# A change to a kernel

A Trainium2 kernel in raw Bass. Each change is traced through the code before it is run; then its result is given, and at the end why.

## The inputs

From the reference program:

~~~python
kernel_name = 'mk_flamingo_gated_d2_seqx_r2_3e72f8'
~~~

The reference program's inputs, by name, type and shape:

~~~text
x: float32 [2, 2048, 512]
ctx_1024: float32 [2, 154, 512]
mask_BxSxS2_ik0: int32 [2, 2048, 154]
g_xattn: float32 [2]
g_ffn: float32 [2]
L0_xattn_wq_w: float32 [512, 512]
L0_xattn_wk_w: float32 [512, 512]
L0_xattn_wv_w: float32 [512, 512]
L0_xattn_dense_w: float32 [512, 512]
L0_xattn_wq_b: float32 [512]
L0_xattn_wk_b: float32 [512]
L0_xattn_wv_b: float32 [512]
L0_xattn_dense_b: float32 [512]
L0_ffn_W1: float32 [512, 2048]
L0_ffn_b1: float32 [2048]
L0_ffn_W2: float32 [2048, 512]
L0_ffn_b2: float32 [512]
L1_xattn_Wq: float32 [512, 512]
L1_xattn_bq: float32 [512]
L1_xattn_Wk: float32 [512, 512]
L1_xattn_bk: float32 [512]
L1_xattn_Wv: float32 [512, 512]
L1_xattn_bv: float32 [512]
L1_xattn_qn_scale: float32 [512]
L1_xattn_qn_bias: float32 [512]
L1_xattn_kn_scale: float32 [512]
L1_xattn_kn_bias: float32 [512]
L1_xattn_vn_scale: float32 [512]
L1_xattn_vn_bias: float32 [512]
L1_xattn_Wo: float32 [512, 512]
L1_xattn_bo: float32 [512]
L1_ffn_w1: float32 [512, 2048]
L1_ffn_b1: float32 [2048]
L1_ffn_w2: float32 [2048, 512]
L1_ffn_b2: float32 [512]
~~~

## The kernel

This version passes the check below. Parts that the changes do not touch are left out, as marked.

~~~python
import concourse.bass as bass
from concourse import mybir
from concourse.alu_op_type import AluOpType as ALU
from contextlib import ExitStack
from dataclasses import dataclass
import numpy as np
DT = mybir.dt
F32, F32R, BF16, F16, I32 = DT.float32, DT.float32r, DT.bfloat16, DT.float16, DT.int32
ACT = mybir.ActivationFunctionType
AX = mybir.AxisListType
B, S, D = 2, 2048, 512
KEYS, HEADS, DH = 154, 16, 32
INNER = 2048
P = 128
KT = D // P
MT = INNER // P
GH = P // DH
CHUNK = 512
QT = CHUNK // P
CPB = S // CHUNK
NCH = B * CPB
TAIL = KEYS - P
SLOT = 32
KPAD = P + SLOT
BIG = float(2.0 ** 100)
LN_EPS, HEAD_LN_EPS = 1e-5, 1e-6
ROUND_256 = float(1.5 * 2 ** 15)
ROUND_4 = float(1.5 * 2 ** 21)
HALF_STEP = 0.125
ROUND_IN = ROUND_256 + HALF_STEP
TO_GRID = ROUND_4 - ROUND_IN - HALF_STEP
ONES_COL = 31
def hi_lo_matmul(nc, out, lhs, rhs, first, last):
    passes = ((0, 0), (0, 1), (1, 0))
    for n, (a, b) in enumerate(passes):
        done = nc.tensor.matmul(out, lhs[a], rhs[b], start=first and n == 0,
                                stop=last and n == len(passes) - 1)
    return done
@dataclass
class Keys:
    hi: object
    lo: object
    bd: object
    tail_hi: object
    tail_lo: object
    v_main: object
    v_tail: object
class Named:
    def __init__(self, nc, ctx, prefix):
        self.nc, self.ctx, self.prefix, self.sems = nc, ctx, prefix, []
        ctx.callback(self.end)
    def end(self):
        self.nc.clear_and_free_semaphores(self.sems)
        self.nc.all_engine_barrier()
    def sb(self, name, shape, dt=F32):
        return self.ctx.enter_context(self.nc.sbuf_tensor(f"{self.prefix}_{name}", shape, dt))
    def ps(self, name, shape, dt=F32):
        return self.ctx.enter_context(self.nc.psum_tensor(f"{self.prefix}_{name}", shape, dt))
    def sem(self, name):
        self.sems.append(self.nc.alloc_semaphore(f"{self.prefix}_{name}"))
        return self.sems[-1]
def constants_phase(nc, ident, ident_bf, gates, ident_dram, gates_dram):
    with ExitStack() as ctx:
        n = Named(nc, ctx, "const")
        loaded, cast = n.sem("loaded"), n.sem("cast")
        block = ctx.enter_context(nc.Block())
        @block.sync
        def _(sp):
            sp.dma_start(ident[:, :], ident_dram).then_inc(loaded, 16)
            sp.dma_start(gates[:, :], gates_dram).then_inc(loaded, 16)
        @block.scalar
        def _(act):
            act.wait_ge(loaded, 32)
            nc.scalar.activation(gates[:, :], gates[:, :], ACT.Tanh).then_inc(cast, 1)
            nc.scalar.activation(ident_bf[:, :], ident[:, :], ACT.Copy).then_inc(cast, 1)
def context_phase(nc, pre, w, ident, norm, wq, wd, keys):
    with ExitStack() as ctx:
        n = Named(nc, ctx, pre + "ctx")
        names = ("ctx", "wk", "wv", "wq", "wd")
        stage = [n.sb(f"stage_{x}", [P, 4 * D]) for x in names]
        ctx_s = [n.sb(f"ctx_{x}", [P, 4 * D], F32R) for x in ("hi", "lo")]
        wk_s = [n.sb(f"wk_{x}", [P, 4 * D], F32R) for x in ("hi", "lo")]
        wv_s = [n.sb(f"wv_{x}", [P, 4 * D], F32R) for x in ("hi", "lo")]
        split = [ctx_s, wk_s, wv_s, wq, wd]
        ctx_v = [x[:, :].rearrange("p (b k c) -> p b k c", b=B, k=KT) for x in ctx_s]
        nat = n.sb("nat", [P, 8, D])
        k_all = n.sb("k_all", [P, B, KT, KPAD])
        row_bias = n.sb("row_bias", [P, 2, D])
        col = n.sb("col", [P, 2, KT])
        v_norm = n.sb("v_norm", [P, 2, D])
        stats = n.sb("stats", [P, 8, 6])
        mv = n.sb("mv", [P, 8, 2])
        rstd = n.sb("rstd", [P, 8])
        minus_half = n.sb("minus_half", [P, 1])
        ps = n.ps("ps", [P, 8, D])
        loaded = [n.sem(f"loaded_{x}") for x in names]
        small_loaded = n.sem("small_loaded")
        zeroed = n.sem("zeroed")
        hi_done, lo_done = n.sem("hi_done"), n.sem("lo_done")
        proj_done = n.sem("proj_done")
        bias_added = n.sem("bias_added")
        stats_done, mv_done = n.sem("stats_done"), n.sem("mv_done")
        half_set, eps_added, rstd_done = n.sem("half_set"), n.sem("eps_added"), n.sem("rstd_done")
        normed, scaled = n.sem("normed"), n.sem("scaled")
        v_ready, v_placed = n.sem("v_ready"), n.sem("v_placed")
        kT_done, k_shifted = n.sem("kT_done"), n.sem("k_shifted")
        k_scaled, k_hi, k_lo, bd_done = n.sem("k_scaled"), n.sem("k_hi"), n.sem("k_lo"), n.sem("bd_done")
        block = ctx.enter_context(nc.Block())
        rows = [slice(DH * j, DH * (j + 1)) for j in range(GH)]
        @block.sync
        def _(sp):
            for st, src, sem in zip(stage, (w["ctxT"], w["wk"], w["wv"], w["wq"], w["wd"]), loaded):
                if src is w["ctxT"]:
                    for b in range(B):
                        sp.dma_start(st[:, :].rearrange("p (b k c) -> p b k c", b=B, k=KT)[:, b],
                                     src[b].rearrange("(k p) c -> p k c", p=P)).then_inc(sem, 16)
                else:
                    sp.dma_start(st[:, :].rearrange("p (k c) -> p k c", k=KT),
                                 src.rearrange("(k p) c -> p k c", p=P)).then_inc(sem, 16)
            sp.dma_start(row_bias[:, 0, :], w["bk_rows"]).then_inc(small_loaded, 16)
            sp.dma_start(row_bias[:, 1, :], w["bv_rows"]).then_inc(small_loaded, 16)
            if norm:
                sp.dma_start(col[:, 0, :], w["k_scale"]).then_inc(small_loaded, 16)
                sp.dma_start(col[:, 1, :], w["k_bias"]).then_inc(small_loaded, 16)
                sp.dma_start(v_norm[:, 0, :], w["v_scale_rows"]).then_inc(small_loaded, 16)
                sp.dma_start(v_norm[:, 1, :], w["v_bias_rows"]).then_inc(small_loaded, 16)
        small = 96 if norm else 32
        @block.scalar
        def _(act):
            for i, (st, (hi, _)) in enumerate(zip(stage, split)):
                act.wait_ge(loaded[i], 32 if i == 0 else 16)
                nc.scalar.activation(hi[:, :], st[:, :], ACT.Copy).then_inc(hi_done, 1)
            if norm:
                act.wait_ge(small_loaded, small)
            for b in range(B):
                for t in range(KT):
                    act.wait_ge(kT_done, b * KT + t // 2 * 2 + 2)
                    src = ps[:, 2 * b + t // 2, (t % 2) * 256:(t % 2) * 256 + KPAD]
                    if norm:
                        nc.scalar.activation(k_all[:, b, t, :], src, ACT.Identity,
                                             scale=col[:, 0, t:t + 1],
                                             bias=col[:, 1, t:t + 1]).then_inc(k_shifted, 1)
                    else:
                        nc.scalar.activation(k_all[:, b, t, :], src, ACT.Copy).then_inc(k_shifted, 1)
            act.wait_ge(zeroed, 4)
            for b in range(B):
                act.wait_ge(k_scaled, b + 1)
                nc.scalar.activation(keys.hi[:, b, :, :], k_all[:, b, :, :], ACT.Copy).then_inc(k_hi, 1)
                act.wait_ge(k_hi, b + 1)
                for j in range(GH):
                    nc.scalar.activation(keys.bd[rows[j], b, :, j, :], k_all[rows[j], b, :, 0:KEYS],
                                         ACT.Copy).then_inc(bd_done, 1)
                    nc.scalar.activation(keys.tail_hi[rows[j], b, :, j, :],
                                         k_all[rows[j], b, :, P:KPAD], ACT.Copy).then_inc(bd_done, 1)
        @block.gpsimd
        def _(pool):
            nc.gpsimd.memset(keys.tail_hi[:, :, :, :, :].bitcast(F32), 0.0).then_inc(zeroed, 1)
            nc.gpsimd.memset(keys.tail_lo[:, :, :, :, :].bitcast(F32), 0.0).then_inc(zeroed, 1)
            nc.gpsimd.memset(keys.v_tail[:, :, :, :], 0.0).then_inc(zeroed, 1)
            nc.gpsimd.memset(keys.bd[:, :, :, :, :].bitcast(F32), 0.0).then_inc(zeroed, 1)
            if norm:
                nc.gpsimd.memset(minus_half[:, :], -0.5).then_inc(half_set, 1)
                pool.wait_ge(half_set, 1)
                for u in range(8):
                    pool.wait_ge(mv_done, u + 1)
                    nc.gpsimd.tensor_scalar(rstd[:, u:u + 1], mv[:, u, 1:2], HEAD_LN_EPS, None,
                                            ALU.add).then_inc(eps_added, 1)
                    pool.wait_ge(eps_added, u + 1)
                    nc.gpsimd.tensor_tensor(rstd[:, u:u + 1], rstd[:, u:u + 1], minus_half[:, :],
                                            ALU.pow).then_inc(rstd_done, 1)
        @block.vector
        def _(dve):
            for i, (st, (hi, lo)) in enumerate(zip(stage, split)):
                dve.wait_ge(hi_done, i + 1)
                nc.vector.tensor_tensor(lo[:, :], st[:, :], hi[:, :].bitcast(F32),
                                        ALU.subtract).then_inc(lo_done, 1)
            dve.wait_ge(small_loaded, small)
            for u in range(8):
                dve.wait_ge(proj_done, u + 1)
                nc.vector.tensor_tensor(nat[:, u, :], ps[:, u, :], row_bias[:, u // 4, :],
                                        ALU.add).then_inc(bias_added, 1)
                if norm:
                    dve.wait_ge(bias_added, u + 1)
                    nc.vector.bn_stats(stats[:, u, :], nat[:, u, :]).then_inc(stats_done, 1)
                    dve.wait_ge(stats_done, u + 1)
                    nc.vector.bn_aggr(mv[:, u, :], stats[:, u, :]).then_inc(mv_done, 1)
            if norm:
                for u in range(8):
                    dve.wait_ge(rstd_done, u + 1)
                    nc.vector.tensor_scalar(nat[:, u, :], nat[:, u, :], mv[:, u, 0:1],
                                            rstd[:, u:u + 1], ALU.subtract,
                                            ALU.mult).then_inc(normed, 1)
                for i in range(4):
                    dve.wait_ge(normed, 5 + i)
                    nc.vector.tensor_tensor(nat[:, 4 + i, :], nat[:, 4 + i, :], v_norm[:, 0, :],
                                            ALU.mult).then_inc(scaled, 1)
                    dve.wait_ge(scaled, i + 1)
                    nc.vector.tensor_tensor(nat[:, 4 + i, :], nat[:, 4 + i, :], v_norm[:, 1, :],
                                            ALU.add).then_inc(v_ready, 1)
            dve.wait_ge(zeroed, 4)
            for b in range(B):
                if norm:
                    dve.wait_ge(v_ready, 2 * b + 2)
                else:
                    dve.wait_ge(bias_added, 4 + 2 * b + 2)
                nc.vector.tensor_copy(keys.v_main[:, b, :], nat[:, 4 + 2 * b, :]).then_inc(v_placed, 1)
                for j in range(GH):
                    v = nat[rows[j], 5 + 2 * b, :].rearrange("p (t g d) -> p t g d", t=KT, g=GH)
                    nc.vector.tensor_copy(keys.v_tail[rows[j], b, :, DH * j:DH * (j + 1)], v[:, :, j, :])\
                        .then_inc(v_placed, 1)
            for b in range(B):
                dve.wait_ge(k_shifted, KT * (b + 1))
                nc.vector.tensor_scalar(k_all[:, b, :, :], k_all[:, b, :, :], float(DH) ** -0.5, None,
                                        ALU.mult).then_inc(k_scaled, 1)
            for b in range(B):
                dve.wait_ge(k_hi, b + 1)
                nc.vector.tensor_tensor(keys.lo[:, b, :, :], k_all[:, b, :, :],
                                        keys.hi[:, b, :, :].bitcast(F32), ALU.subtract).then_inc(k_lo, 1)
                for j in range(GH):
                    dve.wait_ge(bd_done, 2 * GH * b + 2 * j + 2)
                    nc.vector.tensor_tensor(keys.tail_lo[rows[j], b, :, j, :],
                                            k_all[rows[j], b, :, P:KPAD],
                                            keys.tail_hi[rows[j], b, :, j, :].bitcast(F32),
                                            ALU.subtract).then_inc(k_lo, 1)
        @block.tensor
        def _(pe):
            for kind, weights in ((0, wk_s), (1, wv_s)):
                pe.wait_ge(lo_done, 2 + kind)
                for i in range(4):
                    for k in range(KT):
                        lhs = [x[:, i // 2, k, (i % 2) * P:(i % 2 + 1) * P] for x in ctx_v]
                        rhs = [x[:, k * D:(k + 1) * D] for x in weights]
                        done = hi_lo_matmul(nc, ps[:, kind * 4 + i, :], lhs, rhs, k == 0, k == KT - 1)
                    done.then_inc(proj_done, 1)
            if norm:
                pe.wait_ge(normed, 4)
            pe.wait_ge(bias_added, 4)
            for b in range(B):
                for t in range(KT):
                    bank, at = 2 * b + t // 2, (t % 2) * 256
                    nc.tensor.transpose(ps[:, bank, at:at + P], nat[:, 2 * b, t * P:(t + 1) * P],
                                        ident[:, :])
                    nc.tensor.transpose(ps[:, bank, at + P:at + KPAD],
                                        nat[0:SLOT, 2 * b + 1, t * P:(t + 1) * P],
                                        ident[0:SLOT, 0:SLOT]).then_inc(kT_done, 1)
def attention_phase(nc, pre, w, ident, ident_bf, gate, norm, masked, wq, wd, keys, src, dst):
    with ExitStack() as ctx:
        n = Named(nc, ctx, pre + "att")
        pick = n.sb("pick", [P, 2 * KT, P], F32R)
        e_main = n.sb("e_main", [P, KT, DH])
        e_tail = n.sb("e_tail", [P, DH])
        gather = n.sb("gather", [P, HEADS])
# ... lines 253 to 256 left out
        xT = [n.sb(f"xT_{x}", [P, KT, CHUNK], F32R) for x in ("hi", "lo")]
        cT = xT
        QB = 1 if norm else 2
        qT = [[n.sb(f"qT{i}_{x}", [P, KT, CHUNK], F32R) for x in ("hi", "lo")] for i in range(QB)]
        p_main = n.sb("p_main", [P, 2, GH, CHUNK])
# ... lines 262 to 265 left out
        rs = n.sb("rs", [P, KT, QT, GH])
# ... lines 267 to 278 left out
        if masked:
            mask_in = n.sb("mask_in", [P, QT, KEYS], I32)
            maskT_in = n.sb("maskT_in", [P, 2, CHUNK], I32)
            mask_add = n.sb("mask_add", [P, QT, KEYS], BF16)
            maskT_add = n.sb("maskT_add", [P, 2, CHUNK], BF16)
        bank = [n.ps(f"bank{i}", [P, 512]) for i in range(2)]
        score = n.ps("score", [P, GH, 512])
        values = n.ps("values", [P, 512])
        sums = n.ps("sums", [P, 512])
        consts_in, x_loaded, mask_loaded = n.sem("consts_in"), n.sem("x_loaded"), n.sem("mask_loaded")
        xg_loaded = n.sem("xg_loaded")
        zeroed, ones_set = n.sem("zeroed"), n.sem("ones_set")
# ... lines 291 to 299 left out
        max_ps, max_done, neg_ps, neg_done = (n.sem(s) for s in
                                              ("max_ps", "max_done", "neg_ps", "neg_done"))
# ... lines 302 to 309 left out
        NM = KT * QT
# ... lines 311 to 315 left out
        def _(sp):
# ... lines 317 to 344 left out
            if masked:
# ... lines 346 to 348 left out
            if masked:
                load_masks(1)
            for it in range(NCH):
                if it + 2 < NCH:
                    load(it + 2)
                    if masked:
# ... lines 355 to 361 left out
        def _(pool):
            nc.gpsimd.memset(minus_half[:, :], -0.5).then_inc(zeroed, 1)
            nc.gpsimd.memset(eps[:, 0:QT], LN_EPS).then_inc(zeroed, 1)
            nc.gpsimd.memset(eps[:, QT:2 * QT], HEAD_LN_EPS).then_inc(zeroed, 1)
            nc.gpsimd.memset(maxes[:, :, :], 0.0).then_inc(zeroed, 1)
            pool.wait_ge(zeroed, 4)
            nc.gpsimd.memset(maxes[:, :, ONES_COL:ONES_COL + 1], -1.0).then_inc(ones_set, 1)
            def rstd_of(it, mv_done, eps_done, done, m, r, e):
# ... lines 370 to 372 left out
                nc.gpsimd.tensor_tensor(r[:, :], r[:, :], minus_half[:, :], ALU.pow)\
                    .then_inc(done, 1)
# ... lines 375 to 378 left out
            def add_gate_bias(it):
                pool.wait_ge(xg_loaded, 16 * it + 16)
                nc.gpsimd.tensor_tensor(xg[:, :, :], xg[:, :, :],
                                        gate_bias[:, :].unsqueeze(1).broadcast_to([P, QT, D]),
                                        ALU.add).then_inc(xg_done, 1)
            def widen(it, ts):
                pool.wait_ge(recip_done, it + 1)
                for t in ts:
                    if KT * it + t >= RB:
                        pool.wait_ge(rT_ps, KT * it + t - RB + 1)
                    nc.gpsimd.tensor_copy(
                        r_wide[:, t % RB, :, :].rearrange("p q (j d) -> p (q j) d", j=GH),
                        rs[:, t, :, :].rearrange("p q j -> p (q j)").unsqueeze(2)
                        .broadcast_to([P, QT * GH, DH])).then_inc(widened, 1)
# ... lines 393 to 413 left out
        def _(act):
            act.wait_ge(consts_in, n_consts)
            for h in range(2):
                nc.scalar.activation(pick[:, h * KT:(h + 1) * KT, :],
                                     p_main[:, 0, h, :].rearrange("p (t c) -> p t c", c=P), ACT.Copy)\
                    .then_inc(pick_done, 1)
            act.wait_ge(pick_done, 2)
            def xT_front(it, ks):
                for k in ks:
                    act.wait_ge(xT_ps, KT * it + k + 1)
                    nc.scalar.activation(xT[0][:, k, :], bank[k % 2][:, :], ACT.Copy)\
                        .then_inc(xT_hi, 1)
            def q_front(it, ts):
                for t in ts:
                    act.wait_ge(q_ps, KT * it + t + 1)
                    nc.scalar.activation(qT[it % QB][0][:, t, :], bank[t % 2][:, :], ACT.Identity,
                                         bias=q_col[:, 1, t:t + 1]).then_inc(q_hi, 1)
            def q_front_norm(it, ts):
                for t in ts:
# ... lines 433 to 439 left out
                    nc.scalar.activation(qT[0][0][:, t, :], q_full[:, t % 2, :], ACT.Copy)\
                        .then_inc(q_hi, 1)
            def neg_front(it):
                act.wait_ge(neg_ps, it + 1)
                nc.scalar.activation(negT[:, :], sums[:, :], ACT.Copy, scale=-1.0)\
                    .then_inc(neg_done, 1)
            def exps_tail(it):
                for t in range(KT):
# ... lines 448 to 450 left out
                    nc.scalar.activation(p_tail[:, t, :], score[:, t, :], ACT.Exp).then_inc(exp_done, 1)
            def exps_main(it, t):
                if KT * it + t >= 2:
                    act.wait_ge(p_used, KT * it + t - 1)
                for j in range(GH):
                    act.wait_ge(score_ps, NS * it + KT + GH * t + j + 1)
                    nc.scalar.activation(p_main[:, t % 2, j, :], score[:, j, :], ACT.Exp)\
                        .then_inc(exp_done, 1)
            def c_evict(it, t):
# ... lines 460 to 462 left out
                nc.scalar.activation(c_sb[:, it % 2, t, :], values[:, :], ACT.Copy).then_inc(c_out, 1)
            def s_evict(it):
# ... lines 465 to 467 left out
                nc.scalar.activation(s_sb[:, :], sums[:, :], ACT.Copy).then_inc(s_out, 1)
            def cT_back(it, ts):
                for t in ts:
                    act.wait_ge(c_normed, KT * it + t + 1)
                    nc.scalar.activation(cT[0][:, t, :], c_sb[:, it % 2, t, :], ACT.Copy)\
# ... lines 473 to 496 left out
                c_evict(it, 1)
                exps_main(it, 3)
                if it:
                    cT_back(it - 1, (0, 1))
                if more and norm:
                    q_front_norm(it + 1, (0, 1))
                c_evict(it, 2)
                if it:
                    cT_back(it - 1, (2, 3))
                c_evict(it, 3)
                if more and norm:
                    q_front_norm(it + 1, (2, 3))
                s_evict(it)
            cT_back(last, range(KT))
        @block.vector
        def _(dve):
            def norm_stats(it):
                dve.wait_ge(x_loaded, 16 * it + 16)
                for q in range(QT):
                    nc.vector.bn_stats(stats[:, q, :], x_in[:, q, :]).then_inc(x_stats, 1)
                dve.wait_ge(x_stats, QT * it + QT)
                nc.vector.memset(hold[:, :], 0.0)
                for q in range(QT):
                    nc.vector.bn_aggr(mv[:, q, :], stats[:, q, :]).then_inc(x_mv, 1)
            def norm_apply(it):
                dve.wait_ge(x_rstd, it + 1)
                for q in range(QT):
                    nc.vector.tensor_scalar(x_in[:, q, :], x_in[:, q, :], mv[:, q, 0:1],
                                            rstd[:, q:q + 1], ALU.subtract, ALU.mult)\
                        .then_inc(x_norm, 1)
# ... lines 527 to 533 stand in the diff
                if it:
                    dve.wait_ge(score_ps, NS * it)
                nc.vector.tensor_scalar(maskT_add[:, :, :], maskT_in[:, :, :], 0, -BIG,
                                        ALU.is_equal, ALU.mult).then_inc(maskT_done, 1)
            def xT_front(it):
                for k in range(KT):
                    dve.wait_ge(xT_hi, KT * it + k + 1)
                    nc.vector.tensor_tensor(xT[1][:, k, :], bank[k % 2][:, :],
                                            xT[0][:, k, :].bitcast(F32), ALU.subtract)\
                        .then_inc(xT_lo, 1)
            def q_front(it, ts):
                for t in ts:
                    hi, lo = qT[it % QB]
                    dve.wait_ge(q_hi, KT * it + t + 1)
                    nc.vector.scalar_tensor_tensor(lo[:, t, :], bank[t % 2][:, :],
                                                   q_col[:, 1, t:t + 1],
                                                   hi[:, t, :].bitcast(F32), ALU.add,
                                                   ALU.subtract).then_inc(q_lo, 1)
            def q_rows_front(it, qs):
                for q in qs:
                    dve.wait_ge(q_ps, QT * it + q + 1)
                    nc.vector.tensor_tensor(qn[:, q, :], bank[q % 2][:, :], q_rows[:, :], ALU.add)\
                        .then_inc(q_row, 1)
                    dve.wait_ge(q_row, QT * it + q + 1)
                    nc.vector.bn_stats(q_stats[:, q, :], qn[:, q, :]).then_inc(q_st, 1)
            def q_norm_stats(it):
                dve.wait_ge(q_st, QT * it + QT)
                nc.vector.memset(hold[:, :], 0.0)
                for q in range(QT):
                    nc.vector.bn_aggr(q_mv[:, q, :], q_stats[:, q, :]).then_inc(q_agg, 1)
            def q_norm_apply(it):
                dve.wait_ge(q_rs, it + 1)
                for q in range(QT):
                    nc.vector.tensor_scalar(qn[:, q, :], qn[:, q, :], q_mv[:, q, 0:1],
                                            q_rstd[:, q:q + 1], ALU.subtract, ALU.mult)\
                        .then_inc(q_norm, 1)
            def qT_front(it, ts):
                for t in ts:
                    dve.wait_ge(q_hi, KT * it + t + 1)
                    nc.vector.tensor_tensor(qT[0][1][:, t, :], q_full[:, t % 2, :],
                                            qT[0][0][:, t, :].bitcast(F32), ALU.subtract)\
# ... lines 575 to 581 stand in the diff
                nc.vector.tensor_reduce(to, heads, AX.X, ALU.max).then_inc(max_done, 1)
            def c_back(it, ts):
                for t in ts:
                    u = KT * it + t
                    c = c_sb[:, it % 2, t, :]
                    dve.wait_ge(rT_ps, u + 1)
                    nc.vector.tensor_tensor(c, c, bank[t % 2][:, :], ALU.mult).then_inc(c_normed, 1)
                    if t != ts[0]:
                        lo_of(it, t - 1)
                lo_of(it, ts[-1])
            def lo_of(it, t):
                dve.wait_ge(cT_hi, KT * it + t + 1)
                nc.vector.tensor_tensor(cT[1][:, t, :], c_sb[:, it % 2, t, :],
                                        cT[0][:, t, :].bitcast(F32), ALU.subtract).then_inc(cT_lo, 1)
            def recip_of(it):
                dve.wait_ge(sT_ps, it + 1)
                s = sums[:, 0:QT * HEADS].rearrange("p (q t j) -> p q t j", q=QT, t=KT)
                nc.vector.reciprocal(rs[:, :, :, :].rearrange("p t q j -> p q t j"), s)\
                    .then_inc(recip_done, 1)
            def y_back(it, q):
                if q == 0:
                    dve.wait_ge(xg_done, it + 1)
                dve.wait_ge(y_ps, QT * it + q + 1)
                nc.vector.scalar_tensor_tensor(xg[:, q, :], bank[q % 2][:, :], gate, xg[:, q, :],
                                               ALU.mult, ALU.add).then_inc(y_done, 1)
            dve.wait_ge(zeroed, 4)
            norm_stats(0)
            norm_apply(0)
            dve.wait_ge(consts_in, n_consts)
# ... lines 611 to 618 left out
            if masked:
# ... lines 620 to 625 left out
            for m in range(NM):
                max_of(0, m)
            for it in range(NCH):
# ... lines 629 to 633 left out
                if more:
                    for half in ((0, 1), (2, 3)):
                        if norm:
                            q_rows_front(it + 1, half)
                        else:
                            q_front(it + 1, half)
                        if ahead and not norm and half[0] == 0:
# ... lines 641 to 647 left out
                if more and masked:
# ... lines 649 to 659 left out
                for m in range(NM):
# ... lines 661 to 664 left out
                    if m == 3 and more and masked:
# ... lines 666 to 675 left out
        def _(pe):
            q_free = q_filled if norm else q_lo
            def xT_front(it, ks):
                pe.wait_ge(x_norm, QT * it + QT)
                for k in ks:
# ... lines 681 to 686 left out
                    for q in range(QT):
                        done = nc.tensor.transpose(bank[k % 2][:, q * P:(q + 1) * P],
                                                   x_in[:, q, k * P:(k + 1) * P], ident[:, :])
                    done.then_inc(xT_ps, 1)
            def q_front(it, ts):
                pe.wait_ge(xT_lo, KT * it + KT)
                for t in ts:
                    if t >= 2:
                        pe.wait_ge(q_row if norm else q_lo, KT * it + t - 1)
                    for k in range(KT):
                        if norm:
                            lhs = [x[:, k, t * P:(t + 1) * P] for x in xT]
                            rhs = [x[:, k * D:(k + 1) * D] for x in wq]
                        else:
                            lhs = [x[:, k * D + t * P:k * D + (t + 1) * P] for x in wq]
                            rhs = [x[:, k, :] for x in xT]
                        done = hi_lo_matmul(nc, bank[t % 2][:, :], lhs, rhs, k == 0, k == KT - 1)
                    done.then_inc(q_ps, 1)
            def qT_front(it, ts):
                pe.wait_ge(q_norm, QT * it + QT)
                for t in ts:
                    if t >= 2:
                        pe.wait_ge(q_filled, KT * it + t - 1)
                    if it >= 2:
                        pe.wait_ge(c_normed, KT * (it - 2) + t + 1)
                    for q in range(QT):
                        done = nc.tensor.transpose(bank[t % 2][:, q * P:(q + 1) * P],
                                                   qn[:, q, t * P:(t + 1) * P], ident[:, :])
                    done.then_inc(qT_ps, 1)
            def max_of(it, m):
                t, q, b = m // QT, m % QT, it // CPB
                if m == 0 and masked:
                    pe.wait_ge(mask_done, it + 1)
                if q == 0:
                    pe.wait_ge(q_hi, KT * it + t + 1)
                if m >= 2:
# ... lines 723 to 737 stand in the diff
                    pe.wait_ge(s_out, it)
                for q in range(QT):
                    done = nc.tensor.transpose(sums[:, q * P:(q + 1) * P], maxes[:, q, :], ident[:, :])
                done.then_inc(neg_ps, 1)
            def scores_tail(it):
                b = it // CPB
                hi, lo = qT[it % QB]
                pe.wait_ge(q_lo, KT * it + KT)
                if masked:
                    pe.wait_ge(maskT_done, it + 1)
                for t in range(KT):
                    if masked:
                        nc.tensor.matmul(score[:, t, :], ident_bf[:, :], maskT_add[:, 1, :],
                                         start=True, stop=False)
                    kt = [x[:, b, t].rearrange("p j k -> p (j k)") for x in (keys.tail_hi, keys.tail_lo)]
                    hi_lo_matmul(nc, score[:, t, :], kt, [hi[:, t, :], lo[:, t, :]], not masked, False)
            def scores_tail_max(it):
                pe.wait_ge(neg_done, it + 1)
                for t in range(KT):
                    nc.tensor.matmul(score[:, t, :], pick[:, KT + t, :], negT[:, :], start=False,
                                     stop=True).then_inc(score_ps, 1)
            def scores_main(it, t):
                b = it // CPB
                rows = [slice(DH * j, DH * (j + 1)) for j in range(GH)]
                q2 = qT[it % QB]
                k2 = (keys.hi, keys.lo)
                if masked:
                    for j in range(GH):
                        pe.wait_ge(exp_done, NS * it + GH * t + j + 1)
                        nc.tensor.matmul(score[:, j, :], ident_bf[:, :], maskT_add[:, 0, :],
                                         start=True, stop=False)
                for i, (a, c) in enumerate(((0, 0), (0, 1), (1, 0))):
                    for j in range(GH):
                        if i == 0 and not masked:
                            pe.wait_ge(exp_done, NS * it + GH * t + j + 1)
                        nc.tensor.matmul(score[:, j, :], k2[a][rows[j], b, t, 0:P], q2[c][rows[j], t, :],
                                         start=i == 0 and not masked, stop=False)
                for j in range(GH):
                    nc.tensor.matmul(score[:, j, :], pick[rows[j], t, :], negT[rows[j], :],
# ... lines 777 to 781 left out
            def values_part(it, b, t, part):
                if part == 0:
                    pe.wait_ge(exp_done, NS * it + KT + GH * (t + 1))
                    if KT * it + t:
                        pe.wait_ge(c_out, KT * it + t)
                    for j in range(GH):
                        own = slice(DH * j, DH * (j + 1))
                        nc.tensor.matmul(values[own, :], keys.v_tail[:, b, t, own], p_tail[:, t, :],
                                         start=True, stop=False, skip_group_check=True)
                if part == 1:
                    for j in range(GH):
                        head = GH * t + j
                        done = nc.tensor.matmul(values[DH * j:DH * (j + 1), :],
                                                keys.v_main[:, b, DH * head:DH * (head + 1)],
                                                p_main[:, t % 2, j, :], start=False, stop=True,
                                                skip_group_check=True)
                    done.then_inc(c_ps, 1)
                if part == 2:
                    if t == 0 and it:
                        pe.wait_ge(recip_done, it)
                    for j in range(GH):
                        done = nc.tensor.matmul(sums[DH * j:DH * (j + 1), :], e_main[:, t, :],
                                                p_main[:, t % 2, j, :], start=t == 0,
                                                stop=t == KT - 1, skip_group_check=True)
                    if t == 0:
                        for g in range(KT):
                            done = nc.tensor.matmul(sums[DH * g:DH * (g + 1), :], e_tail[:, :],
                                                    p_tail[:, g, :], start=False, stop=False,
                                                    skip_group_check=True)
                    done.then_inc(p_used, 1)
            def sums_front(it):
# ... lines 813 to 815 left out
                for q in range(QT):
                    done = nc.tensor.matmul(sums[:, q * HEADS:(q + 1) * HEADS],
                                            s_sb[:, q * P:(q + 1) * P], gather[:, :],
                                            start=True, stop=True)
                done.then_inc(sT_ps, 1)
            def recips(it, ts):
                for t in ts:
# ... lines 823 to 831 left out
                    for q in range(QT):
                        done = nc.tensor.transpose(bank[t % 2][:, q * P:(q + 1) * P],
                                                   r_wide[:, t % RB, q, :],
                                                   ident[:, :])
                    done.then_inc(rT_ps, 1)
            def y_back(it, i):
# ... lines 838 to 844 left out
                done = hi_lo_matmul(nc, bank[q % 2][:, :], [x[:, k, q * P:(q + 1) * P] for x in cT],
                                    [x[:, k * D:(k + 1) * D] for x in wd], k == 0, k == KT - 1)
                if k == KT - 1:
                    done.then_inc(y_ps, 1)
# ... lines 849 to 853 left out
            for m in range(NM):
                max_of(0, m)
            for it in range(NCH):
# ... lines 857 to 887 left out
                for m in range(NM):
# ... lines 889 to 903 left out
def ffn_phase(nc, pre, w, ident, gate, quantised, src, dst):
    with ExitStack() as ctx:
        n = Named(nc, ctx, pre + "ffn")
        w1 = [n.sb(f"w1_{x}", [P, MT, KT * P], F32R) for x in ("hi", "lo")]
        w2 = [n.sb(f"w2_{x}", [P, MT, D], F32R) for x in ("hi", "lo")]
# ... lines 909 to 911 left out
        xT = [n.sb(f"xT_{x}", [P, KT, CHUNK], F32R) for x in ("hi", "lo")]
        LAG, HB, AB = 3, 4, 3
        h = [n.sb(f"h_{x}", [P, HB, CHUNK], F32R) for x in ("hi", "lo")]
# ... lines 915 to 986 left out
        def _(pool):
# ... lines 988 to 1009 left out
            def residual(it):
                pool.wait_ge(xg_loaded, 16 * it + 16)
                nc.gpsimd.tensor_tensor(xg[:, :, :], xg[:, :, :],
                                        out_bias[:, :].unsqueeze(1).broadcast_to([P, QT, D]),
# ... lines 1014 to 1037 left out
        def _(act):
# ... lines 1039 to 1041 left out
            def xT_front(it, ks):
                if it:
                    act.wait_ge(h_ps, MT * it)
                for k in ks:
                    act.wait_ge(xT_ps, KT * it + k + 1)
                    nc.scalar.activation(xT[0][:, k, :], tr[k % 2][:, :], ACT.Copy)\
                        .then_inc(xT_hi, 1)
            def relu_hi(u):
# ... lines 1050 to 1057 left out
                nc.scalar.activation(h[0][:, u % HB, :], full[:, u % 2, :], ACT.Copy)\
# ... lines 1059 to 1083 left out
            def weights_hi(m):
                for i, (wt, ready) in enumerate(((w1, w1_in), (w2, w2_in))):
                    act.wait_ge(ready, 16 * (m + 1))
                    nc.scalar.activation(wt[0][:, m, :], stage[:, i, :], ACT.Copy)\
# ... lines 1088 to 1235 left out
        def _(pe):
            def xT_front(it, ks):
                pe.wait_ge(x_norm, QT * it + QT)
                for k in ks:
# ... lines 1240 to 1243 left out
                    for q in range(QT):
                        done = nc.tensor.transpose(tr[k % 2][:, q * P:(q + 1) * P],
                                                   x_in[:, q, k * P:(k + 1) * P], ident[:, :])
                    done.then_inc(xT_ps, 1)
            def first_product(it, m):
# ... lines 1249 to 1253 left out
                for k in range(KT):
                    if m == 0:
                        pe.wait_ge(xT_lo, KT * it + k + 1)
                    done = hi_lo_matmul(nc, hid[u % 2][:, :],
                                        [x[:, m, k * P:(k + 1) * P] for x in w1],
                                        [x[:, k, :] for x in xT], k == 0, k == KT - 1)
                done.then_inc(h_ps, 1)
            def second_product(it, m):
                u = MT * it + m
                pe.wait_ge(h_lo, u + 1)
                for q in range(QT):
                    if m == 0 and it:
                        pe.wait_ge(y_bias if quantised else y_done, QT * (it - 1) + q + 1)
                    done = hi_lo_matmul(nc, acc[q][:, :],
                                        [x[:, u % HB, q * P:(q + 1) * P] for x in h],
                                        [x[:, m, :] for x in w2], m == 0, m == MT - 1)
                done.then_inc(h_used, 1)
            xT_front(0, range(KT))
            for it in range(NCH):
                for m in range(MT):
                    first_product(it, m)
                    if m >= LAG:
                        second_product(it, m - LAG)
                    elif it and m < 2:
                        second_product(it - 1, MT - 2 + m)
                    if m == MT - 2 and it < last:
                        xT_front(it + 1, (0, 1))
                if it < last:
                    xT_front(it + 1, (2, 3))
                second_product(it, MT - 3)
            second_product(last, MT - 2)
            second_product(last, MT - 1)
def flamingo_kernel(nc, d, out):
    with ExitStack() as ctx:
        sb = lambda name, shape, dt=F32: ctx.enter_context(nc.sbuf_tensor(name, shape, dt))
        ident, ident_bf = sb("ident", [P, P]), sb("ident_bf", [P, P], BF16)
        gates = sb("gates", [P, 4])
        streams = [nc.dram_tensor(f"stream{i}", [B * S, D], F32).ap() for i in range(3)]
        constants_phase(nc, ident, ident_bf, gates, d["ident"], d["gates"])
        stream = d["x"]
        for layer in range(2):
            pre = f"l{layer}_"
            w = {k[3:]: v for k, v in d.items() if k.startswith(pre)}
            w |= {k: d[k] for k in ("ctxT", "pick", "e_main", "e_tail", "gather", "mask", "maskT")}
            norm = layer == 1
            with ExitStack() as att:
                asb = lambda name, shape, dt: att.enter_context(nc.sbuf_tensor(pre + name, shape, dt))
                wq = [asb(f"wq_{x}", [P, KT * D], F32R) for x in ("hi", "lo")]
                wd = [asb(f"wd_{x}", [P, KT * D], F32R) for x in ("hi", "lo")]
                keys = Keys(asb("k_hi", [P, B, KT, KPAD], F32R), asb("k_lo", [P, B, KT, KPAD], F32R),
                            asb("k_bd", [P, B, KT, GH, KEYS], F32R),
                            asb("k_tail_hi", [P, B, KT, GH, SLOT], F32R),
                            asb("k_tail_lo", [P, B, KT, GH, SLOT], F32R),
                            asb("v_main", [P, B, D], F32), asb("v_tail", [P, B, KT, P], F32))
                context_phase(nc, pre, w, ident, norm, wq, wd, keys)
                attention_phase(nc, pre, w, ident, ident_bf, gates[:, layer:layer + 1], norm,
                                layer == 1, wq, wd, keys, stream, streams[layer])
            stream = streams[layer]
            to = streams[2] if layer == 0 else out
            ffn_phase(nc, pre, w, ident, gates[:, 2 + layer:3 + layer], layer == 1, stream, to)
            stream = to
def kernel(**inputs):
    import concourse.bacc as bacc
    from concourse.bass_utils import run_bass_kernel_spmd
    a = {k: np.asarray(v) for k, v in inputs.items()}
    rows = lambda v: np.ascontiguousarray(np.broadcast_to(v, (P, v.shape[0])))
    cols = lambda v: np.ascontiguousarray(v.reshape(-1, P).T)
    f32 = a["x"].dtype
    d = {"x": a["x"].reshape(B * S, D), "ident": np.eye(P, dtype=f32)}
    d["gates"] = rows(np.concatenate([a["g_xattn"], a["g_ffn"]]))
    c = a["ctx_1024"].transpose(0, 2, 1)
    ctxT = np.zeros((B, D, 2 * P), f32)
    ctxT[:, :, :P] = c[:, :, :P]
    for j in range(GH):
        ctxT[:, :, P + SLOT * j:P + SLOT * j + TAIL] = c[:, :, P:]
    d["ctxT"] = ctxT
    m = a["mask_BxSxS2_ik0"]
    d["mask"] = np.ascontiguousarray(m.reshape(NCH, QT, P, KEYS))
    mt = m.reshape(NCH, CHUNK, KEYS).transpose(0, 2, 1)
    maskT = np.zeros((NCH, P, 2, CHUNK), m.dtype)
    maskT[:, :, 0] = mt[:, :P]
    for j in range(GH):
        maskT[:, SLOT * j:SLOT * j + TAIL, 1] = mt[:, P:]
    d["maskT"] = maskT
    pick = np.zeros((P, 2 * KT, P), f32)
    e_main = np.zeros((P, KT, DH), f32)
    e_tail = np.zeros((P, DH), f32)
    gather = np.zeros((P, HEADS), f32)
    for t in range(KT):
        e_main[:, t, t] = 1.0
        for j in range(GH):
            own = slice(DH * j, DH * (j + 1))
            pick[DH * j + t, t, :] = 1.0
            pick[DH * j + t, KT + t, own] = 1.0
            pick[ONES_COL, KT + t, DH * j + TAIL:DH * (j + 1)] = -BIG
            gather[DH * j + t, GH * t + j] = 1.0
            gather[DH * t + KT + j, GH * t + j] = 1.0
    for j in range(GH):
        e_tail[DH * j:DH * (j + 1), KT + j] = 1.0
    d |= {"pick": pick, "e_main": e_main, "e_tail": e_tail, "gather": gather}
    for layer, names in enumerate((("wq_w", "wk_w", "wv_w", "dense_w", "wq_b", "wk_b", "wv_b", "dense_b"),
                                   ("Wq", "Wk", "Wv", "Wo", "bq", "bk", "bv", "bo"))):
        wq, wk, wv, wd, bq, bk, bv, bd = (a[f"L{layer}_xattn_{x}"] for x in names)
# ... lines 1357 to 1360 left out
        d |= {p + "bk_rows": rows(bk), p + "bv_rows": rows(bv), p + "bd_rows": rows(bd)}
        ffn = ("W1", "b1", "W2", "b2") if layer == 0 else ("w1", "b1", "w2", "b2")
        w1, b1, w2, b2 = (a[f"L{layer}_ffn_{x}"] for x in ffn)
        d |= {p + "w1": w1, p + "b1": cols(b1), p + "w2": w2, p + "b2_rows": rows(b2)}
        if layer == 0:
            d[p + "q_col"] = np.stack([np.ones((P, KT), f32), cols(bq)], 1)
        else:
# ... lines 1368 to 1370 left out
            d |= {p + "bq_rows": rows(bq), p + "k_scale": cols(v["kn_scale"]),
                  p + "k_bias": cols(v["kn_bias"]), p + "v_scale_rows": rows(v["vn_scale"]),
                  p + "v_bias_rows": rows(v["vn_bias"])}
# ... lines 1374 to 1376 left out
    out = nc.dram_tensor("out", [B * S, D], F32, kind="ExternalOutput").ap()
    flamingo_kernel(nc, aps, out)
    r = run_bass_kernel_spmd(nc, [{f"in_{k}": np.ascontiguousarray(v) for k, v in d.items()}], core_ids=[0])
    return r.results[0]["out"].reshape(B, S, D)
~~~

## The check

Each version is built for the chip and then run in the instruction-level simulator with its race detector on. The run must end, and the outputs must be finite and agree with the reference within bounds. A version can fail by a data race, a semaphore race, a deadlock, NaN or inf, wrong values, a read of memory that it has not written, or a refusal by the build. The simulator fills memory that was never written with NaN and refuses most reads of bytes that still belong to an earlier tile. The race detector takes semaphore waits and drains, with what follows from them, as order. Queue order serves between TensorE's matmuls and transposes, except in the row-tile case below; on another engine it does not order a compute instruction's write after an earlier compute instruction's read, whatever the distance. It also counts as data races, when nothing orders them, two engines on one PSUM bank and 32-partition quadrant, reads included; two matmuls from different row tiles of one tiling mode into one bank and quadrant; and two Pool instructions in which different Q7 cores both read or both write the same 16 partitions, the cores being counted from each operand's start partition. A wait on an engine's compute instruction covers its earlier compute instructions. Most reads of SBUF or PSUM bytes last written under another tensor's name are refused, padding included.

## Change 1, to the kernel above

~~~diff
--- before.py
+++ after.py
@@ -527,7 +527,7 @@
             def mask_front(it):
                 dve.wait_ge(mask_loaded, 32 * it + 32)
                 if it:
-                    dve.wait_ge(max_ps, NM * it)
+                    dve.wait_ge(max_ps, 2 * NM * it)
                 nc.vector.tensor_scalar(mask_add[:, :, :], mask_in[:, :, :], 0, -BIG,
                                         ALU.is_equal, ALU.mult).then_inc(mask_done, 1)
             def maskT_front(it):
@@ -575,7 +575,7 @@
                         .then_inc(q_lo, 1)
             def max_of(it, m):
                 t, q = m // QT, m % QT
-                dve.wait_ge(max_ps, NM * it + m + 1)
+                dve.wait_ge(max_ps, 2 * (NM * it + m + 1))
                 heads = score[:, 2 * (m % 2):2 * (m % 2) + 2, 0:2 * KEYS]\
                     .rearrange("p a (h k) -> p a h k", h=2)
                 to = maxes[:, q, :].rearrange("p (j c) -> p j c", c=DH)[:, :, t]
@@ -723,15 +723,17 @@
                     pe.wait_ge(max_done, NM * it + m - 1)
                 elif it:
                     pe.wait_ge(exp_done, NS * it)
+                to = [score[:, 2 * (m % 2) + a, 0:2 * KEYS].rearrange("p (h k) -> p h k", h=2)
+                      for a in range(2)]
+                if masked:
+                    for a in range(2):
+                        nc.tensor.matmul(to[a], ident_bf[:, :], mask_add[:, q, :].unsqueeze(1)
+                                         .broadcast_to([P, 2, KEYS]), start=True, stop=False)
                 for a in range(2):
-                    to = score[:, 2 * (m % 2) + a, 0:2 * KEYS].rearrange("p (h k) -> p h k", h=2)
-                    if masked:
-                        nc.tensor.matmul(to, ident_bf[:, :], mask_add[:, q, :].unsqueeze(1)
-                                         .broadcast_to([P, 2, KEYS]), start=True, stop=False)
-                    done = nc.tensor.matmul(to, qT[it % QB][0][:, t, q * P:(q + 1) * P],
-                                            keys.bd[:, b, t, 2 * a:2 * a + 2, :],
-                                            start=not masked, stop=True)
-                done.then_inc(max_ps, 1)
+                    half = slice(2 * DH * a, 2 * DH * (a + 1))
+                    nc.tensor.matmul(to[a], qT[it % QB][0][half, t, q * P:(q + 1) * P],
+                                     keys.bd[half, b, t, 2 * a:2 * a + 2, :],
+                                     start=not masked, stop=True).then_inc(max_ps, 1)
             def neg_front(it):
                 pe.wait_ge(max_done, NM * it + NM)
                 if it:
~~~

### Trace

1. The diff by hunk.
- mask_front: the DVE wait on `max_ps` goes from `NM * it` to `2 * NM * it`; it guards `mask_add`.
- DVE max_of: the wait goes from `NM * it + m + 1` to `2 * (NM * it + m + 1)`; it guards reads of `score` banks 2(m%2) and 2(m%2)+1.
- PE max_of: `to` becomes a list of two bank slices. Both mask matmuls are issued first. Each data matmul contracts 64 partitions (`half`) of `qT` and `keys.bd` instead of 128. Each data matmul increments `max_ps`, where before only the last did.

2. Arithmetic of the halved contraction. With DH = 32, `half` is 0:64 for a=0 and 64:128 for a=1. `keys.bd` is filled by `keys.bd[rows[j], b, :, j, :]`, with rows[j] = 32j..32j+31, after Pool zeroes the whole buffer (`act.wait_ge(zeroed, 4)` stands before the fill). Head slots `2 * a:2 * a + 2` are 0,1 for a=0, nonzero only in partitions 0–63, and 2,3 for a=1, nonzero only in 64–127. The dropped rows contributed exact zeros. The product is the same apart from summation order at most, and it feeds only the maxima.

3. Shapes and legality. The stationary operand is `qT[half, t, q*P:(q+1)*P]`, [64, 128]. The moving operand is [64, 2, 154], which is 308 columns. The output is [128, 2, 154] fp32, 1232 bytes of a 2048-byte bank. Both operands start at partition 0 or at partition 64, so the two agree, and both starts are among the four allowed row positions. F32R on row tiles already occurs in `scores_main` with `k2[a][rows[j], b, t, 0:P]`. A 64-row tile is half the array. No operand rule is broken.

4. Do two row tiles meet in one bank? For m even, a=0 writes bank 0 and a=1 writes bank 1; for m odd, banks 2 and 3. Banks 0 and 2 therefore always receive the lower 64-row tile, and banks 1 and 3 the upper. The two concurrent matmuls of one m are in separate banks. Unmasked layer 0, m=0 then m=1: banks 0, 1, 2, 3, all different. At m=2, bank 0 is reused by the same row tile, and only after `pe.wait_ge(max_done, NM * it + m - 1)`, which is max_done >= 1. No two different 64-row tiles share a bank.

5. Does the masked case upset accumulation? For a masked m the order is mask to bank 2(m%2), mask to the next bank, then data to each. The mask matmul has `start=True` and covers 128 partitions and the same 308 columns. The Trainium skill's page on PSUM says such a start clears written bits in its own 2 KiB bank only, so the second mask leaves the first bank's bits alone. Each data matmul, `start=not masked` = False, finds set bits and adds. Two groups are open at once, but in different banks.

6. Is a full-array mask matmul followed by a 64-row matmul into the same bank ordered? They are of different tiling modes, and the mask matmul uses every row, the half tile's included, so they are not two row tiles of one mode. `scores_main` already has the shape: `ident_bf` over 128 rows into `score[:, j, :]`, then 32-row products into the same bank with `start=False`. Queue order serves here.

7. Counts on `max_ps`. NM = KT*QT = 16. Each max_of now adds 2.
- it=0, m=0: PE brings it to 2; DVE waits for 2*(0+0+1) = 2.
- it=0, m=1: 4 and 4.
- it=3, m=5: (48+6)*2 = 108; DVE waits for 108.
- it=7, m=15: 256; DVE waits for 256.
Counts agree. The final 256 equals what `mask_loaded` is waited to, `32 * it + 32` at it=7, so its size is nothing new.

8. Could the increments of two row tiles meet a DVE wait out of turn? In layer 0, m=0 a=1 (upper tile) and m=1 a=0 (lower tile) have no wait between them. If m=1 a=0 finished before m=0 a=1, value 2 would be reached with bank 1 incomplete. The Trainium skill's TensorE page states that matmuls start and end in program order, row tiles included; only weight loads are pulled ahead. The check likewise lets a wait on an engine's compute instruction cover its earlier compute instructions. ACT's `score_ps` waits with `+ j + 1` count across 32-row tiles in the same manner, though the increment itself is in a line left out. The value 2 can come only from m=0's pair.

9. Bank reads against PE writes. While DVE reduces banks 0 and 1 for m=0, PE writes banks 2 and 3 for m=1. PE returns to banks 0 and 1 at m=2 after max_done >= 1. For m=3 it waits for 2, which covers m=1. For m<2 with it>0, `pe.wait_ge(exp_done, NS * it)` orders the writes behind ACT's reads and, through those, behind the 32-row products. For the tail scores, `neg_front` has `pe.wait_ge(max_done, NM * it + NM)`; where the calls fall is partly unprinted but unchanged.

10. `mask_add` reuse. mask_front for it=1 waits for max_ps >= 32, all 32 increments of iteration 0. The last increment is on m=15's a=1 matmul, issued after both mask reads, so those reads are covered. At it=7 it waits for 224 = 2*16*7. Had the old 16 stayed, this wait alone would cover only m=0..7.

11. Does the raised wait create a cycle? PE's `mask_done` wait at it+1 needs mask_front(it+1), which needs exactly the increments that all of max_of(it) gives. The same event is waited for as before, only counted double.

12. `qT` reads. `pe.wait_ge(q_hi, KT * it + t + 1)` at q==0 stays in front of both halves, which together read all 128 partitions. Reuse of `qT` is guarded in lines left out; both printed waits on `max_ps` were rescaled, and any unprinted one cannot be judged.

13. Weighing. No fault was found. The riskiest new access is DVE's reduction of bank 2(m%2)+1 while the other row tile runs ahead; it is closed by `dve.wait_ge(max_ps, 2 * (NM * it + m + 1))` together with in-order matmul completion. The version is expected to pass.

Verdict before the run: it passes the check (chance of passing: 88 in 100).

### Result

The version passed the check. It also gave the right result on a Trainium2 chip.

## Why change 1 passed

A near version failed with a data race:

~~~text
PsumBankConflict: PSUM bank conflict (core 0): PE WRITE(l0_att_score) and the earlier PE WRITE(l0_att_score) both use PSUM bank 2, partitions 0-31, and nothing orders them: the earlier instruction is PE instruction #177 and engine PE is only synchronized with PE instructions through #152. PSUM collision: two Tensor Engine matmuls from different row tiles (stationary operands at SBUF partitions 0 and 32, tiling mode 32x128) write the same PSUM bank quadrant (partitions 0-127 and 0-127) without ordering. The PE array runs different row tiles of one tiling mode concurrently; on trn2 this is NRT error 1004 (PSUM_COLLISION) at 4 or more fp32 columns per matmul and silently wrong sums at 1-2 colum [cut]
~~~

From that version to this one (the hunks that bear on the fault; 7 others are left out):

~~~diff
--- before.py
+++ after.py
@@ -148,6 +149,8 @@
                 act.wait_ge(k_hi, b + 1)
                 for j in range(GH):
+                    nc.scalar.activation(keys.bd[rows[j], b, :, j, :], k_all[rows[j], b, :, 0:KEYS],
+                                         ACT.Copy).then_inc(bd_done, 1)
                     nc.scalar.activation(keys.tail_hi[rows[j], b, :, j, :],
-                                         k_all[rows[j], b, :, P:KPAD], ACT.Copy).then_inc(tail_done, 1)
+                                         k_all[rows[j], b, :, P:KPAD], ACT.Copy).then_inc(bd_done, 1)
         @block.gpsimd
         def _(pool):
@@ -155,4 +158,5 @@
             nc.gpsimd.memset(keys.tail_lo[:, :, :, :, :].bitcast(F32), 0.0).then_inc(zeroed, 1)
             nc.gpsimd.memset(keys.v_tail[:, :, :, :], 0.0).then_inc(zeroed, 1)
+            nc.gpsimd.memset(keys.bd[:, :, :, :, :].bitcast(F32), 0.0).then_inc(zeroed, 1)
             if norm:
                 nc.gpsimd.memset(minus_half[:, :], -0.5).then_inc(half_set, 1)
@@ -572,5 +576,5 @@
             def max_of(it, m):
                 t, q = m // QT, m % QT
-                dve.wait_ge(max_ps, GH * (NM * it + m + 1))
+                dve.wait_ge(max_ps, 2 * (NM * it + m + 1))
                 heads = score[:, 2 * (m % 2):2 * (m % 2) + 2, 0:2 * KEYS]\
                     .rearrange("p a (h k) -> p a h k", h=2)
@@ -720,17 +724,15 @@
                 elif it:
                     pe.wait_ge(exp_done, NS * it)
+                to = [score[:, 2 * (m % 2) + a, 0:2 * KEYS].rearrange("p (h k) -> p h k", h=2)
+                      for a in range(2)]
                 if masked:
                     for a in range(2):
-                        to = score[:, 2 * (m % 2) + a, 0:2 * KEYS].rearrange("p (h k) -> p h k", h=2)
-                        nc.tensor.matmul(to, ident_bf[:, :], mask_add[:, q, :].unsqueeze(1)
-                                         .broadcast_to([P, 2, KEYS]), start=True, stop=False,
-                                         skip_group_check=True)
-                for j in (0, 2, 1, 3):
-                    own = slice(DH * j, DH * (j + 1))
-                    to = score[:, 2 * (m % 2) + j // 2, (j % 2) * KEYS:(j % 2 + 1) * KEYS]
-                    done = nc.tensor.matmul(to, qT[it % QB][0][own, t, q * P:(q + 1) * P],
-                                            keys.hi[own, b, t, 0:KEYS], start=not masked, stop=True,
-                                            skip_group_check=True)
-                    done.then_inc(max_ps, 1)
+                        nc.tensor.matmul(to[a], ident_bf[:, :], mask_add[:, q, :].unsqueeze(1)
+                                         .broadcast_to([P, 2, KEYS]), start=True, stop=False)
+                for a in range(2):
+                    half = slice(2 * DH * a, 2 * DH * (a + 1))
+                    nc.tensor.matmul(to[a], qT[it % QB][0][half, t, q * P:(q + 1) * P],
+                                     keys.bd[half, b, t, 2 * a:2 * a + 2, :],
+                                     start=not masked, stop=True).then_inc(max_ps, 1)
             def neg_front(it):
                 pe.wait_ge(max_done, NM * it + NM)
~~~

The likeliest break was two row tiles of one tiling mode writing one PSUM bank. The near version issued four 32-row matmuls, `for j in (0, 2, 1, 3)`, into `score[:, 2 * (m % 2) + j // 2, ...]`. Heads 0 and 1 therefore shared one bank in disjoint columns, over all 128 output partitions. The message names stationary operands at partitions 0 and 32, mode 32x128 and one shared bank. That fits j=0 and j=1 of one m, likely #177, which the message calls the earlier instruction, being j=0; the later instruction's id is not printed.

The rule comes from the message and the check, and the Trainium skill's PSUM page agrees: different row tiles may not access one bank at the same time. Disjoint columns and queue order do not help.

In this version `half = slice(2 * DH * a, 2 * DH * (a + 1))` and `to[a]` tie each row tile to its own bank: rows 0–63 to slices 0 and 2 of `score`, rows 64–127 to slices 1 and 3. One 64-row contraction serves two heads because `keys.bd` is zero off its diagonal blocks. Reuse at m+2 waits for `max_done`.

In `scores_main` four 32-row tiles do run together, but each j has its own bank, `score[:, j, :]`.

The trace in hindsight. Step 4 decided it: it paired each row tile with its bank, which is what the near version got wrong. Step 2 supplies the zero blocks that make the 64-row contraction right, and step 7's counts recount to 2, 4, 108 and 256. The result settles step 6's doubt about a full-array mask matmul followed by a 64-row matmul in one bank, for the checker and for the chip run reported. Step 12 left `qT` reuse open because its lines are left out; step 9 likewise left the call places of the tail scores. The pass shows no fault there in this run.

To carry over. When a matmul is split along its contraction rows into row tiles, list the PSUM bank that each tile writes. Two row tiles of one tiling mode that write the same quadrant need separate banks, or a wait or an explicit drain between them, even where their columns are disjoint.
